# A change to a kernel

A Trainium2 kernel in raw Bass. Each change is traced through the code before it is run; then its result is given, and at the end why.

## The inputs

From the reference program:

~~~python
kernel_name = 'mk_gnn_preln_d1_gnn_r8_ca77dd'
_drawn_inputs = setup_inputs
def setup_inputs(seed: int=0):
    np.random.seed(seed)
    _w = jnp.asarray
    def _rec_inputs():
        import jax
        import jax.numpy as jnp
        _gk = jax.random.key(seed)
        x = -0.000202 + 1 * jax.random.normal(jax.random.fold_in(_gk, 1), (6250, 128), jnp.float32)
        src = jax.random.randint(jax.random.fold_in(_gk, 2), (200000,), 0, 6250, jnp.int32)
        dst = jnp.minimum((6250 * jax.random.uniform(jax.random.fold_in(_gk, 3), (200000,)) ** 2.0).astype(jnp.int32), 49999)
        _o = jnp.argsort(dst, stable=True)
        src = src[_o]
        dst = dst[_o]
        edge_attr_20 = jax.random.uniform(jax.random.fold_in(_gk, 11), (200000, 20), jnp.float32, 0.0, 1)
        edge_weight1 = jax.random.uniform(jax.random.fold_in(_gk, 13), (200000, 1), jnp.float32, 0.0, 1)
        return (x, src, dst, edge_attr_20, edge_weight1)
    x, src, dst, edge_attr_20, edge_weight1 = _rec_inputs()
    def _L0_gnn_setup():
        import jax, jax.numpy as jnp
        import numpy as np
        N_ATOMS = 6250
        N_PAIRS = 200000
        F = 128
        NF = 128
        RBF = 20
        LOG2 = float(np.log(2.0))
        def shifted_softplus(x):
            return jax.nn.softplus(x) - LOG2
        key = jax.random.key(seed)
        ks = jax.random.split(key, 12)
        inv = lambda n: 1.0 / np.sqrt(n)
        return {'atomic_embedding': jax.random.normal(ks[0], (N_ATOMS, F), jnp.float32), 'pair_indices': jax.random.randint(ks[1], (2, N_PAIRS), 0, N_ATOMS, jnp.int32), 'f_ij': jax.random.uniform(ks[2], (N_PAIRS, RBF), jnp.float32), 'f_ij_cutoff': jax.random.uniform(ks[3], (N_PAIRS, 1), jnp.float32), 'W_in': jax.random.normal(ks[4], (F, NF), jnp.float32) * inv(F), 'W_f1': jax.random.normal(ks[5], (RBF, NF), jnp.float32) * inv(RBF), 'b_f1': jnp.zeros((NF,), jnp.float32), 'W_f2': jax.random.normal(ks[6], (NF, NF), jnp.float32) * inv(NF), 'b_f2': jnp.zeros((NF,), jnp.float32), 'W_o1': jax.random.normal(ks[7], (NF, F), jnp.float32) * inv(NF), 'b_o1': jnp.zeros((F,), jnp.float32), 'W_o2': jax.random.normal(ks[8], (F, F), jnp.float32) * inv(F), 'b_o2': jnp.zeros((F,), jnp.float32)}
    _L0_gnn_all = _L0_gnn_setup()
    _L0_gnn_in = {k: v for k, v in _L0_gnn_all.items() if k in ('W_in', 'W_f1', 'b_f1', 'W_f2', 'b_f2', 'W_o1', 'b_o1', 'W_o2', 'b_o2')}
    del _L0_gnn_all
    return {'x': x, 'src': src, 'dst': dst, 'edge_attr_20': edge_attr_20, 'edge_weight1': edge_weight1, 'L0_gnn_W_in': _L0_gnn_in['W_in'], 'L0_gnn_W_f1': _L0_gnn_in['W_f1'], 'L0_gnn_b_f1': _L0_gnn_in['b_f1'], 'L0_gnn_W_f2': _L0_gnn_in['W_f2'], 'L0_gnn_b_f2': _L0_gnn_in['b_f2'], 'L0_gnn_W_o1': _L0_gnn_in['W_o1'], 'L0_gnn_b_o1': _L0_gnn_in['b_o1'], 'L0_gnn_W_o2': _L0_gnn_in['W_o2'], 'L0_gnn_b_o2': _L0_gnn_in['b_o2']}
def setup_inputs(seed=0):
    import zlib
    import numpy as np
    out = dict(_drawn_inputs(seed))
    spreads = {'L0_gnn_b_f1': (0.0, 0.1),
     'L0_gnn_b_f2': (0.0, 0.1),
     'L0_gnn_b_o1': (0.0, 0.1),
     'L0_gnn_b_o2': (0.0, 0.1)}
    factors = {}
    for name, (base, spread) in spreads.items():
        noise = np.random.default_rng([zlib.crc32(name.encode()), seed]).standard_normal(out[name].shape)
        drawn = base * np.exp(spread * noise) if base else spread * noise
        out[name] = jnp.asarray(drawn.astype(out[name].dtype))
    for name, factor in factors.items():
        out[name] = (out[name] * factor).astype(out[name].dtype)
    return out
~~~

## The kernel

This version passes the check below. Parts that the changes do not touch are left out, as marked.

~~~python
from contextlib import ExitStack
import math
import concourse.bass as bass
from concourse import mybir
P = 128
T = 4
CE = P * T
W = 42
KW = 3 * W
U = 16
ON_PE = (3, 7, 11, 15)
BINS = 16
CAP = 64
FIRST_PEELED = 2
SLOTS = 4
FW = P + 1
def gnn_kernel(nc, x, src, src_cols, dst, dst_cols, attr_cols, cutoff_cols, W_in, W_f1, b_f1, W_f2, b_f2, W_o1, b_o1, W_o2, b_o2, out):
    fp32, bf16, fp16, i32, i16 = (mybir.dt.float32, mybir.dt.bfloat16, mybir.dt.float16, mybir.dt.int32, mybir.dt.int16)
    ALU, ACT, AX = mybir.AluOpType, mybir.ActivationFunctionType, mybir.AxisListType
    N, F = x.shape
    NCH, HALVES, RBF, HALF = attr_cols.shape
    assert HALVES == 2 and HALF == CE // 2 and RBF <= 32 and F == P
    G = -(-NCH // P)
    rows_of = [min(P, NCH - g * P) for g in range(G)]
    NB = -(-N // P)
    NLAST = N - (NB - 1) * P
    NQ = -(-NB // 4)
    EB = 3
    NPC = -(-NB // EB)
    assert NLAST == P or (NB % 4 == 1 and NB % EB == 1)
    ACC_ROWS = -(-(N + P) // (10 * P)) * 10 * P
    LN2 = math.log(2.0)
    NU = NCH // U
    NPE = NU * len(ON_PE)
    NL = NB * P // BINS
    JT = BINS * CAP // P
    PC = 3 * F + 2
    NQU = len(ON_PE)
    assert NU >= FIRST_PEELED + 2 and NL <= 512 and NPE % 4 == 0 and NQU % SLOTS == 0 and JT == 2 * SLOTS and F == P
    acc = [nc.dram_tensor(f"acc{t}", (ACC_ROWS, F), fp32, kind="Internal").ap() for t in range(T)]
    xw_parts = nc.dram_tensor("xw_parts", (3, N, F), fp32, kind="Internal").ap()
    src_rows = nc.dram_tensor("src_rows", (NCH, CE), i16, kind="Internal").ap()
    dst_rows = nc.dram_tensor("dst_rows", (NCH, CE), bf16, kind="Internal").ap()
    ctx = ExitStack()
    with ctx:
        def sb(name, shape, dt=fp32):
            return ctx.enter_context(nc.sbuf_tensor(name, shape, dt))
        def sem(name):
            return ctx.enter_context(nc.semaphore(name))
        def high_half(words):
            return words.bitcast(bf16).rearrange("p (n two) -> p n two", two=2)[:, :, 1]
        ident = sb("ident", [P, P])
        ones = sb("ones", [P, P])
        ones_bf = sb("ones_bf", [P, P], bf16)
        column_no = sb("column_no", [P, P])
        row_no = sb("row_no", [P, 1])
        is_row = sb("is_row", [P, 3])
        weight = sb("weight", [P, 1])
        weight_limit = sb("weight_limit", [P, 1])
        weight_bits = sb("weight_bits", [P, 1], i32)
        later_bf = sb("later_bf", [P, P], bf16)
        counting = sb("counting", [P, BINS * CAP], fp16)
        spare_row = sb("spare_row", [P, 1])
        w_in = sb("w_in", [P, F])
        w_f1 = sb("w_f1", [64 + RBF, F])
        w_f2 = sb("w_f2", [P, F])
        w_o1 = sb("w_o1", [P, F])
        w_o2 = sb("w_o2", [P, F])
        bf1 = sb("bf1", [P, 1])
        bf1_negative = sb("bf1_negative", [P, 1])
        bf1_less_ln2 = sb("bf1_less_ln2", [P, P])
        bo1 = sb("bo1", [P, 1])
        bo1_negative = sb("bo1_negative", [P, 1])
        bo1_less_ln2 = sb("bo1_less_ln2", [P, P])
        bf2_row = sb("bf2_row", [P, F])
        bo2_row = sb("bo2_row", [P, F])
        bf2_hi = sb("bf2_hi", [P, F], bf16)
        bf2_mid = sb("bf2_mid", [P, F], bf16)
        bf2_rest = sb("bf2_rest", [P, F])
        bf2_sum = sb("bf2_sum", [P, F])
        bf2_parts = sb("bf2_parts", [P, T, F], bf16)
        stats = sb("stats", [P, NB, 6])
        meanvar = sb("meanvar", [P, NB, 2])
        std = sb("std", [P, NB])
        rstd = sb("rstd", [P, NB])
        region1 = sb("region1", [P, max(3 * G * CE, BINS * NL)])
        src_int = region1[:, 0:NCH * T].bitcast(i32).rearrange("p (c t) -> p c t", t=T)
        dst_f = region1[:, G * CE:2 * G * CE].rearrange("p (g e) -> p g e", g=G)
        accT = region1[:, 0:BINS * NL].rearrange("p (b l) -> p b l", b=BINS)
        pe_src, local_i, bit_i = (region1[:, 2 * G * CE + k * NPE * T:2 * G * CE + (k + 1) * NPE * T].bitcast(i32).rearrange("p (n t) -> p n t", t=T) for k in range(3))
        bin_f = region1[:, 2 * G * CE + 3 * NPE * T:2 * G * CE + 4 * NPE * T].rearrange("p (n t) -> p n t", t=T)
        assert 4 * NPE * T <= G * CE
        region2 = sb("region2", [P, max(NB * F, 4 * T * EB * F, 14 * CE + 6 * T)])
# ... lines 94 to 99 left out
        region3 = sb("region3", [P, max(2 * G * CE, T * BINS * CAP, T * NPE * BINS // 2)])
# ... lines 101 to 114 left out
        ZB = 10
        assert ACC_ROWS // P % ZB == 0
        NZ = ACC_ROWS // P // ZB
# ... lines 118 to 133 left out
        widest = sb("widest", [1, 2])
        narrow = sb("narrow", [1, 1])
        in_order = sb("in_order", [1, 1], i32)
        digits = sb("digits", [P, NPE, T, 2])
        rank = sb("rank", [P, T, NPE])
        place_col = sb("place_col", [P, NPE, T])
        rank_max = sb("rank_max", [P, 1])
        attrT = sb("attrT", [64 + RBF, 4, CE // 2])
        dst_b = sb("dst_b", [P, 4, CE], bf16)
        src_b = sb("src_b", [P, 4, CE], i16)
        xwin = sb("xwin", [P, 4, F])
        dst_now = sb("dst_now", [P, 4, T], i32)
        onehot = sb("onehot", [P, 2, CE], bf16)
        moved = sb("moved", [P, 4, T])
        target = sb("target", [P, 4, T], i32)
        ps_all = ctx.enter_context(nc.psum_tensor("ps", [P, 8, 512], fp32))
        ps = [ps_all[:, i, :] for i in range(8)]
        hidden_ps = ps_all[:, 4:6, 0:CE // 2]
        sums_ps = [ps[0][:, t * FW:(t + 1) * FW] for t in range(T - 1)] + [ps[5][:, CE // 2:CE // 2 + FW]]
        binned_ps = ps[1]
        s_xs = [sem(f"x_loaded{k}") for k in range(4)]
        s_w = sem("weights_loaded")
        s_chunks = [sem("src_loaded"), sem("dst_loaded")]
        s_cols = sem("src_columns_loaded")
        s_cut = sem("cutoff_columns_loaded")
        s_iota = sem("iota_done")
        s_const = sem("constants_ready")
        s_zero = sem("zeros_ready")
        s_accz = sem("accumulators_cleared")
        s_var = sem("variance_ready")
        s_std = sem("std_ready")
        s_chain = sem("dve_chain")
        s_norm = sem("normed_ready")
        s_tr = sem("hT_in_psum")
        s_hT = sem("hT_ready")
        s_xw = sem("xw_in_psum")
        s_part = [sem(f"xw_part{k}_ready") for k in range(3)]
        s_parts = [sem("xw_parts_stored_even"), sem("xw_parts_stored_odd")]
        s_shift = sem("bo1_less_ln2_ready")
        s_bias = sem("bias_sums_in_psum")
        s_biasr = sem("bias_rows_ready")
        s_src16 = sem("src_rows_16_ready")
        s_rel = sem("dst_rows_relative_ready")
        s_rows = sem("chunk_rows_stored")
        s_chf = sem("chunk_rows_float_ready")
        s_col = sem("columns_ready")
        s_diag = sem("diagonals_ready")
        s_bps = sem("bases_in_psum")
        s_base = sem("bases_ready")
        s_inbin = sem("bins_ready")
        s_rkps = sem("ranks_in_psum")
        s_rank = sem("ranks_ready")
        s_rmax = sem("rank_maxima_ready")
        s_rmps = sem("rank_maxima_in_psum")
        s_flag = sem("order_flag_ready")
        s_attr = [sem(f"attr_loaded{k}") for k in range(4)]
        s_dstb = [sem(f"dst_rows_loaded{k}") for k in range(4)]
        s_srcb = [sem(f"src_rows_loaded{k}") for k in range(4)]
        s_xwin = [sem(f"window_loaded{k}") for k in range(4)]
        s_dnow = [sem(f"dst_now_loaded{k}") for k in range(4)]
        s_gath = [sem(f"rows_gathered{k}") for k in range(4)]
        s_scat = [sem(f"scattered{t}") for t in range(T)]
        s_last_sum = sem("last_sums_ready")
        s_hp = sem("hidden_in_psum")
        s_size = sem("hidden_size_ready")
        s_exp = sem("hidden_exp_ready")
        s_log = sem("hidden_log_ready")
        s_h = sem("hidden_ready")
        s_oh = sem("onehot_ready")
        s_same = sem("same_ready")
        s_wcol = sem("message_weights_ready")
        s_last = sem("last_x_reloaded")
        s_go = sem("pool_may_go")
        s_sp_go = sem("sync_may_go")
        s_moved = sem("moved_ready")
        s_idx = sem("targets_ready")
        s_xgp = sem("xg_in_psum")
        s_xg = sem("xg_ready")
        s_fp = sem("filter_in_psum")
        s_msg = sem("message_ready")
        s_sp = sem("sums_in_psum")
        s_s = sem("sums_ready")
        s_place = sem("places_ready")
        s_mid = sem("payload_middle_ready")
        s_pay = sem("payload_ready")
        s_binps = sem("binned_in_psum")
        s_binned = sem("binned_ready")
        s_node = sem("in_node_ready")
        s_dense = sem("node_sums_in_psum")
        s_accT = sem("node_sums_added")
        s_accz_T = sem("node_sums_cleared")
        s_ald = [sem(f"acc_loaded{k}") for k in range(4)]
        s_add01 = sem("acc_0_1_added")
        s_add23 = sem("acc_2_3_added")
        s_add = sem("acc_added")
        s_tp = sem("totalT_in_psum")
        s_t = sem("totalT_ready")
        s_o1 = sem("out_hidden_in_psum")
        s_so = sem("out_size_ready")
        s_eo = sem("out_exp_ready")
        s_lo1 = sem("out_log_ready")
        s_o1s = sem("out_hidden_ready")
        s_o2 = sem("out_in_psum")
        s_o = sem("out_ready")
        s_ost = [sem("out_stored_even"), sem("out_stored_odd")]
        s_res = sem("residual_ready")
        def quad(q):
            b = range(4 * q, min(4 * q + 4, NB))
            return b, (NLAST if b[-1] == NB - 1 and NLAST < P else P)
        def piece(q):
            return range(EB * q, min(EB * q + EB, NB))
        def stores_until(q_end, h):
            return len(range(h, q_end, 2))
        x_pieces = [range(k * NB // 4, (k + 1) * NB // 4) for k in range(4)]
        quads_stored = [len(range(h, NQ, 2)) for h in range(2)]
        def halves(columns):
            return columns.rearrange("p (r c) -> p r c", r=2)
        def known(c):
            return type(c) is int
        def on_pe(u, k):
            return k % U in ON_PE and (not known(u) or 0 <= u * U + k < NU * U)
        def exists(u, k):
            return not known(u) or 0 <= u * U + k < NCH
        def pool_chunk(u, k):
            return exists(u, k) and not on_pe(u, k)
        def pe_until(u, k):
            if known(u):
                return sum(1 for c in range(min(u * U + k + 1, NU * U)) if c % U in ON_PE)
            q, r = divmod(k, U)
            return (u + q) * len(ON_PE) + sum(1 for n in ON_PE if n <= r)
        def pool_until(u, k):
            if known(u):
                return max(0, min(u * U + k + 1, NCH)) - pe_until(u, k)
            q, r = divmod(k, U)
            return (u + q) * (U - len(ON_PE)) + (r + 1 - sum(1 for n in ON_PE if n <= r))
        def wait(eng, semaphore, value):
            if CUR[0] and value <= 0:
                raise RuntimeError("NONPOSITIVE " + str(value))
            if not known(value) or value > 0:
                eng.wait_ge(semaphore, value)
        def after(eng, semaphore, u, k):
            wait(eng, semaphore, u * U + k + 1)
        def after_slot(eng, semaphores, u, k, dmas=1):
            if not known(u) or u * U + k >= 0:
                wait(eng, semaphores[k % 4], (u * (U // 4) + k // 4 + 1) * 16 * dmas)
        def src_rows_until(u, k):
            if known(u):
                return sum(1 for c in range(k % 4, u * U + k + 1, 4) if c % U not in ON_PE or c >= NU * U)
            q, r = divmod(k, U)
            ours = [n for n in range(k % 4, U, 4) if n not in ON_PE]
            return (u + q) * len(ours) + sum(1 for n in ours if n <= r)
        BINNED_AT = {4: (0,), 5: (1, 2), 6: (3, 4), 7: (5, 6), 8: (7,)}
        NODES_AT = ((5, 0, (3, 2)), (6, 0, (1, 0)), (7, 1, (3, 2)), (8, 1, (1, 0)))
        DENSE_AT = ((7, 0), (9, 1))
        ADDED_AT = ((8, 0), (10, 1))
        LAST_DENSE = NU * U - U + ON_PE[-1] + DENSE_AT[-1][0]
        EXTRA = 2 * (SLOTS - 1)
        def tile_of(kk_slot, i):
            return (2 * kk_slot + i) % JT
        def binnings(u, k):
            jobs = []
            for off in sorted(BINNED_AT, reverse=True):
                if (k - off) % U in ON_PE and on_pe(u, k - off):
                    jobs += [(pe_until(u, k - off) - 1, ON_PE.index((k - off) % U) % SLOTS, i) for i in BINNED_AT[off]]
            return jobs
        def dense_jobs(u, k, table, lag):
            jobs = []
            for off, i, *more in sorted(table, reverse=True):
                if (k - off) % U in ON_PE and on_pe(u, k - off):
                    jobs.append((pe_until(u, k - off) - 1, ON_PE.index((k - off) % U) % SLOTS, i, *more))
            if known(u):
                e = u * U + k - LAST_DENSE - 1 - lag
                if 0 <= e < EXTRA:
                    jobs.append((NPE + e // 2, e // 2, e % 2, *[(3, 2, 1, 0) for _ in table[0][2:]]))
            return jobs
        def holds(kk, d):
            return not known(kk) or 0 <= kk - d < NPE
        def nodes_until(kk, i):
            if known(kk):
                return sum(sum(1 for d in range(SLOTS) if holds(q, d)) * (2 if q < kk else i + 1) for q in range(kk + 1))
            return kk * (2 * SLOTS) + SLOTS * (i + 1) - SLOTS * (SLOTS - 1)
        def hybrid_steps(eng, step):
            for k in (-2, -1):
                step(0, k)
            for u in range(FIRST_PEELED):
                for k in range(U):
                    step(u, k)
            CUR[0] = 1
            for k in range(U):
                step(FIRST_PEELED, k)
            CUR[0] = 0
            for turn in range(1, NU - FIRST_PEELED - 1):
                for k in range(U):
                    step(turn + FIRST_PEELED, k)
            for c in range((NU - 1) * U, max(NCH + 2, LAST_DENSE + EXTRA + 3)):
                step(c // U, c % U)
        def general_steps(eng, step):
            turns = (NCH - 2 - 6) // 4
            for i in range(-2, 6):
                step(i, i % 4)
            with eng.Fori(0, turns) as turn:
                for j in range(4):
                    step(turn * 4 + (6 + j), (6 + j) % 4)
            for i in range(6 + turns * 4, NCH + 2):
                step(i, i % 4)
        def there(c):
            return not known(c) or 0 <= c < NCH
        def past(eng, semaphore, c, per=1):
            if not known(c) or c >= 0:
                eng.wait_ge(semaphore, c * per + per)
        def past_slot(eng, semaphores, c, slot, dmas=1):
            if not known(c) or c >= 0:
                eng.wait_ge(semaphores[slot], (c - slot) * (4 * dmas) + 16 * dmas)
        def both(eng, value_of, hybrid, general):
            eng.wait_ge(s_flag, 1)
            flag = value_of()
            with eng.If(flag == 1):
                hybrid()
            with eng.Else():
                general()
        CUR = [0]
        block = ctx.enter_context(nc.Block())
        @block.sync
        def _(sp):
            def load_nodes(k):
                b = x_pieces[k]
                whole = b if b[-1] < NB - 1 or NLAST == P else b[:-1]
                sp.dma_start(xs[:, whole[0]:whole[-1] + 1, :],
                             x[whole[0] * P:(whole[-1] + 1) * P, :].rearrange("(b p) f -> p b f", p=P)).then_inc(s_xs[k], 16)
                if len(whole) < len(b):
                    sp.dma_start(xs[0:NLAST, NB - 1, :], x[(NB - 1) * P:N, :]).then_inc(s_xs[k], 16)
            def load_chunks(k):
                tile = chunk_i[:, k]
                for g in range(G):
                    r = rows_of[g]
                    sp.dma_start(tile[0:r, g, :], (src, dst)[k][g * P:g * P + r, :]).then_inc(s_chunks[k], 16)
# ... lines 370 to 379 left out
            def clear(t, k):
                sp.dma_start(acc[t].rearrange("(k p r) f -> k p (r f)", p=P, r=ZB)[k], zeros).then_inc(s_accz, 16)
# ... lines 382 to 384 left out
            def store_rows(semaphore, a, tile):
                for g in range(G):
                    sp.wait_ge(semaphore, g + 1)
                    sp.dma_start(a[g * P:g * P + rows_of[g], :], tile[0:rows_of[g], g, :]).then_inc(s_rows, 16)
# ... lines 389 to 408 left out
            def after_parts():
                for h in range(2):
                    sp.wait_ge(s_parts[h], 16 * 3 * quads_stored[h])
            def load_attr(c, slot):
                for r in range(2):
                    sp.dma_start(attrT[64 * r:64 * r + RBF, slot, :],
                                 attr_cols[bass.ds(c, 1), r, :, :].rearrange("o k e -> k (o e)")).then_inc(s_attr[slot], 16)
            def reload_nodes():
                whole = NB if NLAST == P else NB - 1
                sp.dma_start(xs[:, 0:whole, :], x[0:whole * P, :].rearrange("(b p) f -> p b f", p=P)).then_inc(s_last, 16)
                if NLAST < P:
                    sp.dma_start(xs[0:NLAST, NB - 1, :], x[(NB - 1) * P:N, :]).then_inc(s_last, 16)
            def hybrid_loads():
                def step(u, k):
                    n, slot = k + 2, (k + 2) % 4
                    if exists(u, n):
                        c = u * U + n
                        after(sp, s_hp, u, n - 4)
                        sp.sem_inc(s_sp_go, 1)
                        load_attr(c, slot)
                        after(sp, s_oh, u, n - 4)
                        sp.sem_inc(s_sp_go, 1)
                        sp.dma_start(dst_b[:, slot, :], dst_rows[bass.ds(c, 1), :].to_broadcast([P, CE])).then_inc(s_dstb[slot], 16)
                    if pool_chunk(u, n):
                        wait(sp, s_same, pool_until(u, n - 4))
                        sp.sem_inc(s_sp_go, 1)
                        sp.dma_start(src_b[:, slot, :], src_rows[bass.ds(u * U + n, 1), :].to_broadcast([P, CE])).then_inc(s_srcb[slot], 16)
                    n, slot = k + 1, (k + 1) % 4
                    if exists(u, n):
                        base = sp.value_load(base_row[0:1, bass.ds(u * U + n, 1)], min_val=0, max_val=N - W)
                        after(sp, s_xgp, u, n - 4)
                        sp.sem_inc(s_sp_go, 1)
                        if known(u) and u * U + n == 0:
                            after_parts()
                        sp.dma_start(xwin[0:KW, slot, :], xw_parts[:, bass.ds(base, W), :]).then_inc(s_xwin[slot], 16)
# ... lines 444 to 450 left out
                def step(i, m):
                    c, slot = i + 2, (m + 2) % 4
                    if there(c):
                        past(sp, s_hp, c - 4)
                        sp.sem_inc(s_sp_go, 1)
                        load_attr(c, slot)
                        past(sp, s_same, c - 4)
                        sp.sem_inc(s_sp_go, 1)
                        sp.dma_start(src_b[:, slot, :], src_rows[bass.ds(c, 1), :].to_broadcast([P, CE])).then_inc(s_srcb[slot], 16)
                        past_slot(sp, s_gath, c - 4, slot, T)
                        sp.sem_inc(s_sp_go, 1)
                        sp.dma_start(dst_now[:, slot, :], dst_cols[:, bass.ds(c, 1), :].rearrange("p o t -> p (o t)")).then_inc(s_dnow[slot], 16)
# ... lines 463 to 494 left out
            def scatter(t, slot):
                pool.sem_inc(s_go, 1)
                nc.gpsimd.indirect_dma_start(
                    out=acc[t], out_offset=bass.IndirectOffsetOnAxis(ap=target[:, slot, t:t + 1], axis=0),
                    in_=summed[:, slot, t, 0:F], in_offset=None,
                    compute_op=ALU.add).then_inc(s_scat[t], 16)
            def hybrid_scatters():
                def step(u, k):
                    n = k - 1
                    if pool_chunk(u, n):
                        wait(pool, s_idx, pool_until(u, n))
                        wait(pool, s_s, pool_until(u, n))
                        for t in range(T):
                            wait(pool, s_scat[t], 16 * (pool_until(u, n) - 1))
                            scatter(t, n % 4)
# ... lines 510 to 513 left out
                def step(i, m):
                    c, slot = i + 1, (m + 1) % 4
                    if there(c):
                        past(pool, s_xg, c - 4)
                        past_slot(pool, s_dnow, c, slot)
                        pool.sem_inc(s_go, 1)
                        for t in range(T):
                            nc.gpsimd.indirect_dma_start(
                                out=gathered[:, slot, t, :], out_offset=None, in_=xw_parts[0],
                                in_offset=bass.IndirectOffsetOnAxis(ap=dst_now[:, slot, t:t + 1], axis=0)).then_inc(s_gath[slot], 16)
                    c, slot = i - 1, (m - 1) % 4
                    if there(c):
                        past(pool, s_idx, c)
                        past(pool, s_s, c)
                        for t in range(T):
                            past(pool, s_scat[t], c - 1, 16)
                            scatter(t, slot)
# ... lines 531 to 560 left out
            def relu(q):
                blocks, last = quad(q)
                w = (len(blocks) - 1) * P + last
                act.wait_ge(s_tr, q + 1)
                if q >= 2:
                    act.wait_ge(s_xw, q - 1)
                nc.scalar.activation(hT[:, q % 2, 0:w], ps[q % 2][:, 0:w], ACT.Relu).then_inc(s_hT, 1)
# ... lines 568 to 581 left out
            def softplus(z, bias, a, steps, value):
                nc.scalar.activation(a, z, ACT.Abs, bias=bias).then_inc(steps[0], 1)
                act.wait_ge(steps[0], value)
                nc.scalar.activation(a, a, ACT.Exp, scale=-1.0).then_inc(steps[1], 1)
                act.wait_ge(steps[1], value)
                nc.scalar.activation(a, a, ACT.Ln, bias=1.0).then_inc(steps[2], 1)
            def take_sums(slot):
                nc.scalar.activation(summed[:, slot, T - 1, :], sums_ps[T - 1], ACT.Copy).then_inc(s_last_sum, 1)
                nc.scalar.activation(summed[:, slot, 0:T - 1, :].rearrange("p t c -> p (t c)"), ps[0][:, 0:(T - 1) * FW], ACT.Copy).then_inc(s_s, 1)
# ... lines 591 to 598 left out
                def step(u, k):
                    jobs = binnings(u, k)
                    n = k + 1
                    if exists(u, n):
                        after(act, s_hp, u, n)
                        after(act, s_h, u, n - 2)
                        softplus(hidden_ps, bf1[:, 0:1], halves(hidden_exp[:, n % 2, :]), (s_size, s_exp, s_log), u * U + n + 1)
                    for job in jobs[:1]:
                        take_binned(*job)
                    n = k
                    if exists(u, n):
                        after(act, s_xgp, u, n)
                        after(act, s_msg, u, n - 2)
                        for t in range(T):
                            last = nc.scalar.activation(xg[:, n % 2, t * F:(t + 1) * F], ps[3][:, t * F:(t + 1) * F], ACT.Copy,
                                                        scale=cut_col[:, bass.ds(u * U + n, 1), t])
                        last.then_inc(s_xg, 1)
                    for job in jobs[1:]:
                        take_binned(*job)
                    n = k - 1
                    if pool_chunk(u, n):
                        wait(act, s_sp, pool_until(u, n))
                        for t in range(T):
                            wait(act, s_scat[t], 16 * pool_until(u, n - 4))
                        wait(act, s_moved, pool_until(u, n - 4))
                        take_sums(n % 4)
                hybrid_steps(act, step)
            def general_evacuations():
                def step(i, m):
                    c, odd = i + 1, (m + 1) % 2
                    if there(c):
                        past(act, s_hp, c)
                        past(act, s_h, c - 2)
                        softplus(hidden_ps, bf1[:, 0:1], halves(hidden_exp[:, odd, :]), (s_size, s_exp, s_log), c + 1)
                    c, slot, odd = i, m, m % 2
                    if there(c):
                        past_slot(act, s_gath, c, slot, T)
                        past(act, s_msg, c - 2)
                        for t in range(T):
                            last = nc.scalar.activation(xg[:, odd, t * F:(t + 1) * F], gathered[:, slot, t, :], ACT.Copy,
                                                        scale=cut_col[:, bass.ds(c, 1), t])
                        last.then_inc(s_xg, 1)
                    c, slot = i - 1, (m - 1) % 4
                    if there(c):
                        past(act, s_sp, c)
                        for t in range(T):
                            past(act, s_scat[t], c - 4, 16)
                        past(act, s_moved, c - 4)
                        take_sums(slot)
# ... lines 648 to 664 left out
        def _(dve):
            chain = [0]
            def link(ins):
                chain[0] += 1
                ins.then_inc(s_chain, 1)
                dve.wait_ge(s_chain, chain[0])
            V = nc.vector
            V.memset(ones[:, :], 1.0)
            V.memset(ones_bf[:, :], 1.0)
            dve.wait_ge(s_iota, 3)
            V.tensor_scalar(ident[:, :], column_no[:, :], row_no[:, 0:1], None, ALU.is_equal)
            link(V.tensor_scalar(weight_bits[:, :], row_no[:, 0:1], -1.0, 127.0 + 63.0, ALU.mult, ALU.add))
            link(V.tensor_scalar(weight[:, :].bitcast(i32), weight_bits[:, :], 23, None, ALU.logical_shift_left))
# ... lines 678 to 683 left out
            for k in range(3):
                V.tensor_scalar(is_row[:, k:k + 1], row_no[:, 0:1], float(k), None, ALU.is_equal)
            V.tensor_scalar(spare_row[:, :], row_no[:, 0:1], float(N), None, ALU.add).then_inc(s_const, 1)
            dve.wait_ge(s_const, 1)
# ... lines 688 to 719 left out
            def normalize(q):
                for b in quad(q)[0]:
                    r = P if b < NB - 1 else NLAST
                    last = V.tensor_scalar(normed[0:r, b, :], xs[0:r, b, :], meanvar[0:r, b, 0:1], rstd[0:r, b:b + 1],
                                           ALU.subtract, ALU.mult)
                last.then_inc(s_norm, 1)
# ... lines 726 to 758 left out
            def bases():
                dve.wait_ge(s_bps, 1)
                V.tensor_copy(base_row[0:1, 0:NCH], ps[6][0:1, 0:NCH]).then_inc(s_base, 1)
                link(V.tensor_reduce(widest[0:1, 0:1], ps[7][0:1, 0:NCH], AX.X, ALU.max))
            def bins():
                dve.wait_ge(s_cols, 16)
                dve.wait_ge(s_src16, G)
                dve.wait_ge(s_iota, 3)
                for r, k in enumerate(ON_PE):
                    last = V.tensor_copy(pe_src[:, :, :].rearrange("p (u r) t -> p u r t", r=len(ON_PE))[:, :, r, :],
                                         src_int[:, 0:NU * U, :].rearrange("p (u k) t -> p u k t", k=U)[:, :, k, :])
                link(last)
                V.tensor_scalar(local_i[:, :, :], pe_src[:, :, :], 4, None, ALU.logical_shift_right)
                link(V.tensor_scalar(pe_src[:, :, :], pe_src[:, :, :], BINS - 1, None, ALU.bitwise_and))
                V.tensor_scalar(bit_i[:, :, :], local_i[:, :, :], 1, None, ALU.bitwise_and)
                link(V.tensor_copy(bin_f[:, :, :], pe_src[:, :, :]))
                V.tensor_copy(digits[:, :, :, 1], bit_i[:, :, :])
                V.tensor_tensor(digits[:, :, :, 0], local_i[:, :, :], bit_i[:, :, :], ALU.subtract)
                for t in range(T):
                    V.tensor_tensor(in_bin[:, t, :, :], bin_f[:, :, t].unsqueeze(2).to_broadcast([P, NPE, BINS]),
                                    counting[:, 0:BINS].unsqueeze(1).to_broadcast([P, NPE, BINS]), ALU.is_equal).then_inc(s_inbin, 1)
            def ranks(j):
                t, h = divmod(j, 2)
                half = slice(h * (NPE // 2), (h + 1) * (NPE // 2))
                n = NPE // 4
                counts = ps_all[:, 4:6, 0:n * BINS].rearrange("p s (n b) -> p s n b", b=BINS)
                own = in_bin[:, t, half, :].rearrange("p (s n) b -> p s n b", s=2)
                dve.wait_ge(s_rkps, j + 1)
                for s in range(2):
                    last = V.tensor_tensor(counts[:, s], counts[:, s], own[:, s], ALU.mult)
                link(last)
                V.tensor_reduce(rank[:, t, half].rearrange("p (s n) -> p s n", s=2), counts, AX.X, ALU.add).then_inc(s_rank, 1)
            def flag():
                dve.wait_ge(s_rank, 2 * T)
                V.scalar_tensor_tensor(place_col[:, :, :].rearrange("p n t -> p t n"), bin_f[:, :, :].rearrange("p n t -> p t n"), float(CAP),
                                       rank[:, :, :], ALU.mult, ALU.add)
                V.tensor_reduce(rank_max[:, :], rank[:, :, :].rearrange("p t n -> p (t n)"), AX.X, ALU.max).then_inc(s_rmax, 1)
                dve.wait_ge(s_rmps, 1)
                link(V.tensor_reduce(widest[0:1, 1:2], ps[7][0:1, 0:P], AX.X, ALU.max))
                link(V.tensor_scalar(narrow[0:1, 0:1], widest[0:1, 0:1], float(W), None, ALU.is_lt))
                V.scalar_tensor_tensor(in_order[0:1, 0:1], widest[0:1, 1:2], float(CAP), narrow[0:1, 0:1],
                                       ALU.is_lt, ALU.mult).then_inc(s_flag, 1)
            normalize(0)
            normalize(1)
            for q in range(NQ + 2):
                if q >= 2:
                    less_high(q - 2, 1)
                if q + 2 < NQ:
                    normalize(q + 2)
                if q == 2:
                    extremes(range(0, (G + 1) // 2))
                if q == 3:
                    extremes(range((G + 1) // 2, G))
                if q == 4:
                    diagonals()
                if q == 8:
                    bases()
                if 1 <= q <= NQ:
                    less_high(q - 1, 0)
            bins()
            for j in range(2 * T):
                ranks(j)
            flag()
            dve.wait_ge(s_col, 1)
            dve.wait_ge(s_tr, NQ)
            V.tensor_copy(message[:, :, :, F:FW].rearrange("p h t o -> p (h t) o"),
                          weight[:, 0:1].unsqueeze(1).to_broadcast([P, 2 * T, 1])).then_inc(s_wcol, 1)
            def duplicates(c, slot, same_half):
                V.tensor_tensor(same_half.rearrange("p (t e) -> p t e", t=T),
                                src_b[:, slot, :].rearrange("p (t e) -> p t e", t=T),
                                src_col[:, bass.ds(c, 1), :].rearrange("p o t -> p (o t)").unsqueeze(2).to_broadcast([P, T, P]),
                                ALU.is_equal).then_inc(s_same, 1)
            def move(slot):
                V.tensor_scalar(moved[:, slot, :], summed[:, slot, :, F], weight_limit[:, 0:1], spare_row[:, 0:1], ALU.is_gt, ALU.mult).then_inc(s_moved, 1)
            def aim(c, slot):
                V.tensor_tensor(target[:, slot, :], moved[:, slot, :], src_col[:, bass.ds(c, 1), :].rearrange("p o t -> p (o t)"),
                                ALU.max).then_inc(s_idx, 1)
            def combine(odd):
                V.scalar_tensor_tensor(halves(hidden[:, odd, :]), hidden_ps, bf1_negative[:, 0:1], halves(hidden_exp[:, odd, :]),
                                       ALU.max, ALU.add).then_inc(s_h, 1)
            def hybrid_work():
                def places(u, n, tiles):
                    kk = pe_until(u, n) - 1
                    h = ON_PE.index(n % U) % 2
                    if tiles[0] == 0:
                        wait(dve, s_binps, (kk - 1) * JT)
                    for t in tiles:
                        V.tensor_scalar(place[:, h, t, :], counting[:, :], place_col[:, bass.ds(kk, 1), t], None,
                                        ALU.is_equal).then_inc(s_place, 1)
                def step(u, k):
                    n = k - 2
                    if pool_chunk(u, n):
                        wait(dve, s_s, pool_until(u, n))
                        move(n % 4)
                        wait(dve, s_moved, pool_until(u, n))
                        for t in range(T):
                            wait(dve, s_scat[t], 16 * pool_until(u, n - 4))
                        aim(u * U + n, n % 4)
                    n = k + 1
                    if exists(u, n):
                        after_slot(dve, s_dstb, u, n)
                        after(dve, s_xgp, u, n - 2)
                        V.tensor_scalar(onehot[0:KW, n % 2, :], dst_b[0:KW, n % 4, :], row_in_window[0:KW, 0:1], None,
                                        ALU.is_equal).then_inc(s_oh, 1)
                        after(dve, s_log, u, n)
                        after(dve, s_fp, u, n - 1 - 1)
                        combine(n % 2)
                    for kk, h, i in dense_jobs(u, k, ADDED_AT, 1):
                        j = tile_of(h, i)
                        wait(dve, s_dense, kk * 2 + i + 1)
                        into = accT[:, 2 * j:2 * j + 2, :]
                        if known(kk) and kk < SLOTS:
                            V.tensor_copy(into, ps_all[:, 6:8, 0:NL]).then_inc(s_accT, 1)
                        else:
                            wait(dve, s_accT, (kk - SLOTS) * 2 + i + 1)
                            V.tensor_tensor(into, into, ps_all[:, 6:8, 0:NL], ALU.add).then_inc(s_accT, 1)
                    n = k
                    if pool_chunk(u, n):
                        wait(dve, s_srcb[n % 4], 16 * src_rows_until(u, n))
                        wait(dve, s_sp, pool_until(u, n - 2))
                        duplicates(u * U + n, n % 4, same[:, n % 2, :])
                    if exists(u, n):
                        after(dve, s_fp, u, n)
                        after(dve, s_xg, u, n)
                        filtered = ps[2].rearrange("p (t f) -> p t f", t=T)
                        gate = xg[:, n % 2, :].rearrange("p (t f) -> p t f", t=T)
                        if on_pe(u, n):
                            kk = pe_until(u, n) - 1
                            wait(dve, s_binps, (kk - 1) * JT)
                            V.tensor_tensor(payload[:, ON_PE.index(n % U) % 2, :, 0:F], filtered, gate, ALU.mult).then_inc(s_msg, 1)
                            places(u, n, (0, 1))
                        else:
                            V.tensor_tensor(message[:, n % 2, :, 0:F], filtered, gate, ALU.mult).then_inc(s_msg, 1)
                    n = k - 1
                    if on_pe(u, n):
                        kk = pe_until(u, n) - 1
                        h = ON_PE.index(n % U) % 2
                        whole, middle, low = (payload[:, h, :, i * F:(i + 1) * F] for i in range(3))
                        def top(i):
                            return payload_high[:, h, :, i * F:(i + 1) * F]
                        after(dve, s_msg, u, n)
                        V.tensor_copy(payload[:, h, :, 3 * F:PC], digits[:, bass.ds(kk, 1), :, :].rearrange("p o t d -> p (o t) d"))
                        V.tensor_tensor(middle, whole, top(0), ALU.subtract).then_inc(s_mid, 1)
                        wait(dve, s_mid, kk + 1)
                        V.tensor_tensor(low, middle, top(1), ALU.subtract).then_inc(s_pay, 1)
                    if on_pe(u, k - 2):
                        places(u, k - 2, (2,))
                    if on_pe(u, k - 3):
                        places(u, k - 3, (3,))
                    for kk, h, i, ages in dense_jobs(u, k, NODES_AT, 0):
                        j = tile_of(h, i)
                        wait(dve, s_dense, kk * 2 + i - 1)
                        for d in ages:
                            if holds(kk, d):
                                slot = (h - d) % SLOTS
                                wait(dve, s_binned, (kk - d) * JT + i + 2 * d + 1)
                                V.tensor_scalar(in_node[:, i, slot, :], counting[:, 0:NL], binned[:, slot, j, 3 * F:3 * F + 1],
                                                binned[:, slot, j, 3 * F + 1:PC], ALU.subtract, ALU.is_equal).then_inc(s_node, 1)
                hybrid_steps(dve, step)
                dve.wait_ge(s_accT, 2 * NPE + EXTRA)
            def general_work():
                V.memset(accT, 0.0).then_inc(s_accz_T, 1)
                dve.wait_ge(s_accz_T, 1)
                def step(i, m):
                    c, slot = i - 2, (m - 2) % 4
                    if there(c):
                        past(dve, s_s, c)
                        move(slot)
                        past(dve, s_moved, c)
                        for t in range(T):
                            past(dve, s_scat[t], c - 4, 16)
                        aim(c, slot)
                    c, odd = i + 1, (m + 1) % 2
                    if there(c):
                        past(dve, s_log, c)
                        past(dve, s_fp, c - 2)
                        combine(odd)
                    c, slot, odd = i, m, m % 2
                    if there(c):
                        past_slot(dve, s_srcb, c, slot)
                        past(dve, s_sp, c - 2)
                        duplicates(c, slot, same[:, odd, :])
                        past(dve, s_fp, c)
                        past(dve, s_xg, c)
                        V.tensor_tensor(message[:, odd, :, 0:F], ps[2].rearrange("p (t f) -> p t f", t=T),
                                        xg[:, odd, :].rearrange("p (t f) -> p t f", t=T), ALU.mult).then_inc(s_msg, 1)
# ... lines 945 to 971 left out
            def out_hidden(q):
                n, h = len(piece(q)) * P, q % 2
                dve.wait_ge(s_lo1, q + 1)
                if q >= 2:
                    dve.wait_ge(s_o2, q - 1)
                V.scalar_tensor_tensor(hid_o[:, h, 0:n], ps[4 + h][:, 0:n], bo1_negative[:, 0:1], log_o[:, h, 0:n], ALU.max, ALU.add).then_inc(s_o1s, 1)
# ... lines 978 to 989 left out
                    with_pe_part(q - 1)
                if 2 <= q < NPC + 2:
                    out_hidden(q - 2)
                if q >= 3:
                    finish(q - 3)
        @block.tensor
        def _(pe):
            MM, TR = nc.tensor.matmul, nc.tensor.transpose
            pe.wait_ge(s_const, 1)
            def tr(q):
                blocks, last = quad(q)
                pe.wait_ge(s_norm, q + 1)
                if q >= 2:
                    pe.wait_ge(s_hT, q - 1)
                for j, b in enumerate(blocks):
                    r = last if j == len(blocks) - 1 else P
                    ins = TR(ps[q % 2][:, j * P:j * P + r], normed[0:r, b, :], ident[0:r, 0:r])
                ins.then_inc(s_tr, 1)
            def product(q):
                blocks, last = quad(q)
                pe.wait_ge(s_hT, q + 1)
                if q >= 2:
                    pe.wait_ge(s_part[0], q - 1)
                for j, b in enumerate(blocks):
                    r = last if j == len(blocks) - 1 else P
                    ins = MM(ps[2 + q % 2][0:r, j * F:(j + 1) * F], hT[:, q % 2, j * P:j * P + r], w_in[:, :], start=True, stop=True)
                ins.then_inc(s_xw, 1)
            def bases():
                pe.wait_ge(s_diag, 1)
                pe.wait_ge(s_biasr, 1)
                for k in range(2):
                    for g in range(G):
                        r = rows_of[g]
                        ins = MM(ps[6 + k][:, g * P:g * P + r], ones[0:r, :], diag[0:r, g, k, 0:r], start=True, stop=True)
                ins.then_inc(s_bps, 1)
            def ranks(j):
                t, h = divmod(j, 2)
                n = NPE // 4
                pe.wait_ge(s_inbin, t + 1)
                wait(pe, s_rank, j)
                for s in range(2):
                    first = h * (NPE // 2) + s * n
                    for b in range(t + 1):
                        ins = MM(ps[4 + s][:, 0:n * BINS], ones_bf[:, :] if b < t else later_bf[:, :],
                                 in_bin[:, b, first:first + n, :].rearrange("p n b -> p (n b)"), start=(b == 0), stop=(b == t))
                ins.then_inc(s_rkps, 1)
            pe.wait_ge(s_w, 16 * 10)
            pe.wait_ge(s_shift, 1)
            MM(ps[6][:, 0:F], bf1_less_ln2[:, :], w_f2[:, :], start=True, stop=True)
            MM(ps[6][:, F:2 * F], bo1_less_ln2[:, :], w_o2[:, :], start=True, stop=True).then_inc(s_bias, 1)
            for q in range(NQ + 1):
                if q < NQ:
                    tr(q)
                if q >= 1:
                    product(q - 1)
                    if q == 7:
                        bases()
            for j in range(2 * T):
                ranks(j)
            pe.wait_ge(s_rmax, 1)
            TR(ps[7][0:1, 0:P], rank_max[:, 0:1], ident[:, :]).then_inc(s_rmps, 1)
            def hidden_product(slot):
                for r in range(2):
                    rows = slice(64 * r, 64 * r + RBF)
                    ins = MM(hidden_ps[:, r, :], w_f1[rows, :], attrT[rows, slot, :], start=True, stop=True)
                ins.then_inc(s_hp, 1)
            def filter_product(odd):
                MM(ps[2], ones_bf[:, :], bf2_parts[:, :, :].rearrange("p t f -> p (t f)"), start=True, stop=False, skip_group_check=True)
                for t in range(T):
                    ins = MM(ps[2][:, t * F:(t + 1) * F], hidden[:, odd, t * P:(t + 1) * P], w_f2[:, :],
                             start=False, stop=(t == T - 1), skip_group_check=True)
                ins.then_inc(s_fp, 1)
            def same_product(odd, tiles):
                for t in tiles:
                    ins = MM(sums_ps[t], same[:, odd, t * P:(t + 1) * P], message[:, odd, t, :], start=True, stop=True)
                return ins
            payload_high = payload.rearrange("p h t c -> p (h t c)").bitcast(bf16).rearrange(
                "p (h t c two) -> p h t c two", h=2, t=T, two=2)[:, :, :, :, 1]
            def bin_up(kk, h, i):
                j = tile_of(h, i)
                if i == 0:
                    wait(pe, s_pay, kk + 1)
                    wait(pe, s_place, T * (kk + 1))
                wait(pe, s_binned, kk * JT + i)
                for t in range(T):
                    ins = MM(binned_ps[:, 0:PC], place[:, h % 2, t, j * P:(j + 1) * P], payload_high[:, h % 2, t, :],
                             start=(t == 0), stop=(t == T - 1))
                ins.then_inc(s_binps, 1)
            def add_nodes(kk, h, i):
                j = tile_of(h, i)
                wait(pe, s_node, nodes_until(kk, i))
                wait(pe, s_accT, kk * 2 + i)
                ages = [d for d in (3, 2, 1, 0) if holds(kk, d)]
                for d in ages:
                    slot = (h - d) % SLOTS
                    for part in range(3):
                        for r in range(2):
                            rows = slice(r * CAP, (r + 1) * CAP)
                            ins = MM(ps[6 + r][:, 0:NL], binned[rows, slot, j, part * F:(part + 1) * F], in_node[rows, i, slot, :],
                                     start=(d == ages[0] and part == 0), stop=(d == ages[-1] and part == 2))
                ins.then_inc(s_dense, 1)
            def hybrid_products():
                def step(u, k):
                    jobs = binnings(u, k)
                    for job in jobs[:1]:
                        bin_up(*job)
                    n = k + 1
                    if exists(u, n):
                        after_slot(pe, s_attr, u, n, 2)
                        after(pe, s_h, u, n - 1)
                        wait(pe, s_last_sum, pool_until(u, n - 3))
                        hidden_product(n % 4)
                    n = k
                    if exists(u, n):
                        after(pe, s_oh, u, n)
                        after_slot(pe, s_xwin, u, n)
                        after(pe, s_xg, u, n - 1)
                        for t in range(T):
                            ins = MM(ps[3][:, t * F:(t + 1) * F], onehot[0:KW, n % 2, t * P:(t + 1) * P],
                                     high_half(xwin[0:KW, n % 4, :]), start=True, stop=True)
                        ins.then_inc(s_xgp, 1)
                        after(pe, s_h, u, n)
                        after(pe, s_msg, u, n - 1)
                        filter_product(n % 2)
                    for job in dense_jobs(u, k, DENSE_AT, 0):
                        add_nodes(*job)
                    for job in jobs[1:]:
                        bin_up(*job)
                    n = k - 1
                    if pool_chunk(u, n):
                        wait(pe, s_same, pool_until(u, n))
                        after(pe, s_msg, u, n)
                        wait(pe, s_s, pool_until(u, n) - 1)
                        same_product(n % 2, range(T - 1))
                        if exists(u, n + 2):
                            after(pe, s_h, u, n + 2)
                        same_product(n % 2, (T - 1,)).then_inc(s_sp, 1)
                hybrid_steps(pe, step)
            def general_products():
                def step(i, m):
                    c, slot = i + 1, (m + 1) % 4
                    if there(c):
                        past_slot(pe, s_attr, c, slot, 2)
                        past(pe, s_h, c - 1)
                        past(pe, s_last_sum, c - 3)
                        hidden_product(slot)
                    c, odd = i, m % 2
                    if there(c):
                        past(pe, s_h, c)
                        past(pe, s_msg, c - 1)
                        filter_product(odd)
                    c, odd = i - 1, (m - 1) % 2
                    if there(c):
                        past(pe, s_same, c)
                        past(pe, s_msg, c)
                        past(pe, s_s, c - 1)
                        same_product(odd, range(T - 1))
                        if there(c + 2):
                            past(pe, s_h, c + 2)
                        same_product(odd, (T - 1,)).then_inc(s_sp, 1)
                general_steps(pe, step)
            pe.wait_ge(s_wcol, 1)
            both(pe, lambda: pe.value_load(in_order[0:1, 0:1], min_val=0, max_val=1), hybrid_products, general_products)
            for q in range(NPC + 2):
                if q < NPC:
# ... lines 1155 to 1176 left out
_WEIGHTS = ['L0_gnn_W_in', 'L0_gnn_W_f1', 'L0_gnn_b_f1', 'L0_gnn_W_f2', 'L0_gnn_b_f2', 'L0_gnn_W_o1', 'L0_gnn_b_o1',
            'L0_gnn_W_o2', 'L0_gnn_b_o2']
def kernel(**inputs):
# ... lines 1180 to 1188 left out
    def rows(a, mode):
        return _np.pad(a.reshape(edges), (0, spare), mode=mode).reshape(chunks, CE)
    def columns(a):
        return a.reshape(chunks, T, P).transpose(2, 0, 1)
# ... lines 1193 to 1206 left out
    for name, a in laid.items():
        a = _np.ascontiguousarray(a)
        arrays[f"in_{name}_dram"] = a
        args.append(nc.dram_tensor(f"in_{name}_dram", a.shape, _mybir.dt.from_np(a.dtype), kind="ExternalInput").ap())
    shape = arrays["in_x_dram"].shape
    args.append(nc.dram_tensor("out_dram", shape, _mybir.dt.float32, kind="ExternalOutput").ap())
# ... lines 1213 to 1216 left out
~~~

## The check

Each version is built for the chip and then run in the instruction-level simulator with its race detector on. The run must end, and the outputs must be finite and agree with the reference within bounds. A version can fail by a data race, a semaphore race, a deadlock, NaN or inf, wrong values, a read of memory that it has not written, or a refusal by the build. The simulator fills memory that was never written with NaN and refuses most reads of bytes that still belong to an earlier tile.

## Change 1, to the kernel above

~~~diff
--- before.py
+++ after.py
@@ -7,8 +7,8 @@
 CE = P * T
 W = 42
 KW = 3 * W
-U = 16
-ON_PE = (3, 7, 11, 15)
+U = 12
+ON_PE = (2, 5, 8, 11)
 BINS = 16
 CAP = 64
 FIRST_PEELED = 2
~~~

### Trace

1. Single hunk. `U` goes from 16 to 12 and `ON_PE` from (3, 7, 11, 15) to (2, 5, 8, 11), so PE chunks come every 3 chunks instead of 4. It touches `NU`, `NPE`, `region1`, `in_bin`, `digits`, `rank`, `place_col`, bank columns in `ranks`, slot counts in `after_slot` and `src_rows_until`, and the schedule tables `BINNED_AT`, `NODES_AT`, `DENSE_AT`, `ADDED_AT` with `s_binps`, `s_binned`, `s_place`, `s_msg`.

2. Sizes. 200000 / 512 gives NCH = 391, G = 4. NU = 391 // 12 = 32 (was 24), NPE = 128 (was 96). `assert 4 * NPE * T <= G * CE`: 2048 <= 2048 holds. `NPE % 4 == 0` and `NQU % SLOTS == 0` hold. `region3` takes max(4096, 4096, 4*128*16//2 = 4096), so it does not grow. `digits`, `rank` and `place_col` grow by 1024 + 512 + 512 = 2048 bytes per partition; the total cannot be formed because declarations are left out.

3. Does `ranks` overrun a bank? n = NPE // 4 = 32, n * BINS = 512 fp32, exactly one 2 KiB bank, which the Trainium skill's PSUM page gives as the matmul limit. Legal.

4. Slot arithmetic. 12 is a multiple of 4, so `semaphores[k % 4]` with `u * (U // 4) + k // 4 + 1` still counts chunk c's loads: c = 14 (u=1, k=2) gives 3+0+1 = 4, and chunks 2, 6, 10, 14 are four loads. PE chunks now fall in all four slots; `src_rows_until` counts only chunks outside `ON_PE` in the same slot, matching the `pool_chunk` guard on the load. Closed.

5. Could `raise RuntimeError("NONPOSITIVE ...")` fire at u = 2? The oldest job at u=2, k=0 is `ADDED_AT` offset 10: chunk 14, kk = 4, and the wait is (4-4)*2+1+1 = 2. At offset 7, chunk 17 has kk = 5. The printed waits are positive. `take_binned` is partly left out and cannot be checked.

6. Which branch runs? `in_order` is 1 when the widest window is below 42 and the largest rank below 64. The window does not depend on U. A bin expects 512/16 = 32 rows per chunk, so 64 is far off in 128*16 bins; with dst = 6250 u², the widest span averages about 32 per chunk. The hybrid branch is expected.

7. Binning schedule. Jobs for a PE chunk come at offsets 4 to 8, tiles 0 / 1,2 / 3,4 / 5,6 / 7. With chunk 2 as kk=0: step 6 tile 0, step 7 tiles 1,2, step 8 tiles 3,4, step 9 tiles 5,6, step 10 tile 7. Chunk 5 (kk=1) starts at step 9. The reversed offset sort gives step 9 the jobs (0,5), (0,6), (1,0); step 10 gives (0,7), (1,1), (1,2). So (1,0) stands before (0,7) in the PE program. Under spacing 4, offsets 8 and 4 met, and tile 7 went first.

8. Question: can (1,0) pass? `wait(pe, s_binned, kk * JT + i)` needs 8. Tile (0,7) is behind it on the same queue, so only seven kk=0 tiles have been binned. Its evacuation comes from `take_binned`, whose body is left out.

9. A stop on printed lines alone: DVE, step 8, chunk 8, kk = 2. `wait(dve, s_binps, (kk - 1) * JT)` needs 8 before the payload multiply that increments `s_msg` to 9. `s_binps` is incremented in `bin_up`. PE step 9 runs only `jobs[:1]`, tile (0,5), first, bringing the count to at most 6. Then `after(pe, s_msg, u, n - 1)` with n = 9 waits for `s_msg` >= 9 before `filter_product`, and (0,6), (1,0) come after that. DVE waits for 8 from PE, and PE waits for the multiply from DVE.

10. Does spacing 4 close the same pair? There kk=2 is chunk 11 and tile (0,7) is `jobs[:1]` at step 11; by then PE has passed only `s_msg` waits up to chunk 10, so the count reaches 8. The cycle is new with spacing 3.

11. Does anything fail earlier? kk = 0 and kk = 1 wait for at most 0 on `s_binps` and pass. Pool slot reuse of `summed`, `moved` and `target` still waits through `pool_until(u, n - 4)`. No printed race comes before step 8.

12. Weighing: the PE/DVE cycle in step 9 holds on every schedule once the hybrid branch runs, in the first unit; step 8 adds a second. The space total is the unresolved remainder. The forecast is a hang.

Verdict before the run: it deadlocks (chance of passing: 3 in 100).

### Result

The version failed with a data race.

~~~text
RaceCondition: Single-core race (core 0)
READ(region3) without proper synchronization with prior op WRITE(region3) which is DVE instruction #320, but this READ is only synchronized with DVE instructions through #318.
Prior Instruction I-28113 : DVE TensorScalarPtr out=[dt.bfloat16@region3_set+3072:[[8192, 128], [1, 1024]]] in=[dt.float16@counting_set:[[1024, 128], [1, 1024]], dt.float32@place_col_set+3:[[512, 128], [4, 1]]] op0=AluOpType.is_equal reverse0=False op1=AluOpType.bypass reverse1=False apply_transpose=False is_tensor_scalar_addr=False is_scalar_tensor_tensor=False is_tensor_tensor_scan=False negate_second_output=False  update:S[places_ready]++1
Current Instruction I-40123 :  PE Matmult out=[dt.float32@ps_set+512:[[4096, 128], [1, 386]]] in=[dt.bfloat16@region5_set+2317:[[6176, 128], [2, 386]], dt.bfloat16@region3_set+3072:[[8192, 128], [1, 128]]] start_tensor_calc=False stop_tensor_calc=True tile_size=(128, 128) tile_position=(0, 0)  update:S[binned_in_psum]++1
~~~

## Trying a fix

PE reads `place` half 0, `t` = 3 (`region3_set+3072`) in `bin_up`; DVE #320 wrote it, but PE is ordered only through #318. `wait(pe, s_place, T * (kk + 1))` assumes four increments per chunk in order. `ON_PE = (2, 5, 8, 11)` breaks that: DVE step 5 runs `places(u, n, (0, 1))` for chunk 5 before `places(u, k - 3, (3,))` for chunk 2. Count 4 arrives with chunk 5's first tile; the needed tile is sixth. With that wait kept as tile 3's only guard, a repair must write tile 3 before the next PE chunk, so at `k - 2`. The same spacing breaks `BINNED_AT`: its five-step span interleaves bins and leaves too few `s_binps` increments at step 8, the cycle in trace steps 8 and 9. All eight bins must fit offsets 4 to 6.

~~~diff
--- before.py
+++ after.py
@@ -283,5 +283,5 @@
             ours = [n for n in range(k % 4, U, 4) if n not in ON_PE]
             return (u + q) * len(ours) + sum(1 for n in ours if n <= r)
-        BINNED_AT = {4: (0,), 5: (1, 2), 6: (3, 4), 7: (5, 6), 8: (7,)}
+        BINNED_AT = {4: (0, 1, 2), 5: (3, 4, 5), 6: (6, 7)}
         NODES_AT = ((5, 0, (3, 2)), (6, 0, (1, 0)), (7, 1, (3, 2)), (8, 1, (1, 0)))
         DENSE_AT = ((7, 0), (9, 1))
@@ -903,7 +903,5 @@
                         V.tensor_tensor(low, middle, top(1), ALU.subtract).then_inc(s_pay, 1)
                     if on_pe(u, k - 2):
-                        places(u, k - 2, (2,))
-                    if on_pe(u, k - 3):
-                        places(u, k - 3, (3,))
+                        places(u, k - 2, (2, 3))
                     for kk, h, i, ages in dense_jobs(u, k, NODES_AT, 0):
                         j = tile_of(h, i)
~~~

Tile 3 now precedes the next PE chunk's tiles, so every multiple of four on `s_place` means whole chunks. Chunk 2's bin 7 leaves PE in step 8 after waits reaching only `s_msg` 8, so DVE gets `s_binps` 8. Node, dense and added jobs keep their order; dense offset 9 precedes bin 7 in the same PE step. The main risk is the left-out `take_binned`, whose slot wait likely follows `s_dense` per tile; a coarser wait could deadlock. Chance of passing: 80 in 100.

The patched version passed the check.

The run confirms that race and deadlock are both gone on the simulated order; the patched version was not run on a chip, and neither hunk was tested alone. It cures the fault and keeps spacing 3. Given up are tile 3's extra step and the five-step spread of bins. Two phrases overstate: "so at `k - 2`", since the `k - 3` call placed ahead of the `n = k` block would serve, and "must fit offsets 4 to 6", since bin 7 may lead offset 7.

## Why change 1 failed

The wait for `T * (kk + 1)` proves chunk kk's four tiles ready only if no increment of a later chunk can help to fill that count, which follows from the code. At spacing 4, tile 3's step came before the next chunk's first tiles. The second rule: PE must issue a chunk's last bin before it waits for the payload multiply that needs that bin. A chip is exposed too: the Trainium skill's overview page calls unsynchronised access a real hazard, and PE could multiply tile 3's old bytes.

The trace in hindsight. Step 1 listed `s_place`, but no step counted its increments, and step 11's "No printed race comes before step 8" is false. Writing out DVE's step 5 against PE's first `bin_up` for kk=0 at step 6, which reads all four tiles, would have shown it.

The cycle of steps 8 and 9 recounts correctly: `s_binps` is at most 6 when PE waits for `s_msg` of chunk 8, while DVE waits for 8. One number in trace step 10 is off: before schedule step 11 the last `s_msg` wait that PE passes is for chunk 9, not chunk 10, and the conclusion there stands. The failing run did not reach the cycle, since the race is met at PE's schedule step 6. The patched version lacks it: its `BINNED_AT` ends at offset 6, so PE issues kk=0's tile 7 in step 8, before the wait for chunk 8's multiply in step 9.

To carry over. When a change packs pipelined chunks closer, write out the increment order of every semaphore shared by successive chunks. If a later chunk's early increments precede an earlier chunk's last one, a wait for the sum of the increments up to and including the earlier chunk no longer proves that this chunk is complete.
